# A change to a kernel

A Trainium2 kernel in raw Bass. Each change is traced through the code before it is run; then its result is given, and at the end why.

## The inputs

The reference program's inputs, by name, type and shape:

~~~text
x: float32 [4, 512, 512]
ctx_2048: float32 [4, 64, 512]
mask_BxSxS2_ff0: float32 [4, 512, 64]
g_xattn: float32 [2]
g_ffn: float32 [2]
L0_xattn_wq: float32 [512, 2048]
L0_xattn_wk: float32 [512, 512]
L0_xattn_wv: float32 [512, 512]
L0_xattn_wo: float32 [2048, 512]
L0_xattn_wk_ctx: float32 [512, 512]
L0_xattn_wv_ctx: float32 [512, 512]
L0_xattn_q_norm_w: float32 [128]
L0_xattn_k_norm_w: float32 [128]
L0_ffn_gate_w: float32 [16, 512]
L0_ffn_w_gate: float32 [16, 512, 352]
L0_ffn_w_up: float32 [16, 512, 352]
L0_ffn_w_down: float32 [16, 352, 512]
L0_ffn_sw_gate: float32 [512, 704]
L0_ffn_sw_up: float32 [512, 704]
L0_ffn_sw_down: float32 [704, 512]
L1_xattn_wq: float32 [512, 512]
L1_xattn_bq: float32 [512]
L1_xattn_wk: float32 [512, 512]
L1_xattn_bk: float32 [512]
L1_xattn_wv: float32 [512, 512]
L1_xattn_bv: float32 [512]
L1_xattn_wo: float32 [512, 512]
L1_xattn_bo: float32 [512]
L1_ffn_w1: float32 [2048, 512]
L1_ffn_g1: float32 [512]
L1_ffn_w2: float32 [2048, 512]
L1_ffn_g2: float32 [512]
L1_ffn_w3: float32 [512, 2048]
L1_ffn_g3: float32 [2048]
~~~

## The kernel

This version passes the check below. Parts that the changes do not touch are left out, as marked.

~~~python
from contextlib import ExitStack
import numpy as np
import concourse.bass as bass
from concourse import mybir
F32 = mybir.dt.float32
F32R = mybir.dt.float32r
BF16 = mybir.dt.bfloat16
F16 = mybir.dt.float16
I32 = mybir.dt.int32
ALU = mybir.AluOpType
ACT = mybir.ActivationFunctionType
AX = mybir.AxisListType
P = 128
B = 4
L = 512
D = 512
KD = D // P
NT = B * L // P
BT = L // P
T = 64
HD = 128
KVH = 4
GH = 4
KEYS = T + L
E = 16
TOPK = 4
I = 352
# ... lines 28 to 30 left out
H1 = 16
# ... lines 32 to 35 left out
FFN_PIECES = F1 * D // (P * 512)
# ... lines 37 to 40 left out
class Chain:
    def __init__(self, eng, sem):
        self.eng, self.sem, self.before, self.count = eng, sem, 0, 0
    def base(self, before):
        self.before, self.count = before, 0
# ... lines 46 to 48 left out
    def order(self):
        self.eng.wait_ge(self.sem, self.before + self.count)
class Scope:
# ... lines 52 to 57 left out
    def sb(self, name, shape, dt=F32):
        return self.ctx.enter_context(self.nc.sbuf_tensor(f"{self.stage}_{name}", shape, dt))
    def ps(self, name, shape, dt=F32):
        return self.ctx.enter_context(self.nc.psum_tensor(f"{self.stage}_{name}", shape, dt))
    def sem(self, name):
        self.sems.append(self.nc.alloc_semaphore(f"{self.stage}_{name}"))
        return self.sems[-1]
def hold(eng):
    eng.nop(nofuse=True)
def mm3(pe, out, lhs_hi, lhs_lo, rhs_hi, rhs_lo, first, last):
    pe.matmul(out, lhs_hi, rhs_lo, start=first, stop=False)
    pe.matmul(out, lhs_lo, rhs_hi, start=False, stop=False)
    return pe.matmul(out, lhs_hi, rhs_hi, start=False, stop=last)
# ... lines 71 to 92 stand in the diff
    ACT_HEAD, DVE_HEAD = 2, 3
    def live(s, ahead):
# ... lines 95 to 101 stand in the diff
        return i if s == BEGIN else s + ahead if BT <= s + ahead < PERIOD else None
    def bank_order(firsts):
        taken = []
        for s in range(BEGIN, END):
            for name, i in steps(PE_ORDER, s):
# ... lines 107 to 110 left out
                elif name == "R":
# ... lines 112 to 117 left out
    TR_USE = bank_order("PKTZRH")
    def walk(eng, order, do):
# ... lines 120 to 122 left out
    PIECES = 3 * FFN_PIECES
# ... lines 124 to 147 left out
    def loads(part):
        return lambda t: 16 * (2 * (t // PERIOD) + part + 1)
    def until(eng, sem, count, t, m):
        if m is not None:
            assert count(t) > 0
            eng.wait_ge(sem, count(t) + (count(t + PERIOD) - count(t)) * m)
        elif count(t) > 0:
            eng.wait_ge(sem, count(t))
# ... lines 156 to 159 left out
    with ExitStack() as ctx:
        s_ = Scope(nc, ctx, "a0")
        raw = s_.sb("raw", [P, KD, 512])
        whi = s_.sb("whi", [P, 2, KD, 512], F32R)
        wlo = s_.sb("wlo", [P, 2, KD, 512], F32R)
        wkvh = s_.sb("wkvh", [P, KD, 2 * HD], F32R)
        wkvl = s_.sb("wkvl", [P, KD, 2 * HD], F32R)
# ... lines 167 to 173 stand in the diff
        vf = s_.sb("vf", [P, 2, BT + 1, HD])
        xn = s_.sb("xn", [P, 2, D])
        stats, mv = s_.sb("stats", [P, 2, 6]), s_.sb("mv", [P, 2, 2])
        veps, rstd = s_.sb("veps", [P, 2]), s_.sb("rstd", [P, 2])
# ... lines 178 to 184 stand in the diff
        pT = s_.sb("pT", [P, 2, GH * P])
        oth = s_.sb("oth", [P, GH * P], F32R)
        otl = s_.sb("otl", [P, GH * P], F32R)
        ssq, msq, srq = (s_.sb(n, [P, 2, NH]) for n in ("ssq", "msq", "srq"))
        ssc, msc, src = (s_.sb(n, [P, 2, KVH]) for n in ("ssc", "msc", "src"))
        nmax, rs, rec = (s_.sb(n, [P, 2, GH]) for n in ("nmax", "rs", "rec"))
        pw = s_.sb("pw", [P, 2, 512])
        tern = s_.sb("tern", [P, 2, 512], BF16)
        below = s_.sb("below", [P, 512], BF16)
        sabs, thr, nthr = s_.sb("sabs", [P, PIECES]), s_.sb("thr", [P, 3]), s_.sb("nthr", [P, 3])
        mhalf = s_.sb("mhalf", [P, NH])
        heps = s_.sb("heps", [P, NH])
        wrow = sq[:].rearrange("p h d -> p (h d)")[:, 0:2 * HD].rearrange("p (j d) -> p j d", j=2)
        ctx_raw = qa[:].rearrange("p u h d -> p (u h d)")[:, 0:2 * D].rearrange("p (t d) -> p t d", t=2)
        wkv = pw[:].rearrange("p u n -> p (u n)").rearrange("p (k a n) -> p k a n", k=KD, a=2)
        even, odd = (pr[u][:].rearrange("p h n -> p (h n)") for u in range(2))
        ctxT = even[:, 0:2 * D].rearrange("p (k n) -> p k n", k=KD)
        csq = even[:, 2 * D:3 * D].rearrange("p (h d) -> p h d", h=KVH)
# ... lines 203 to 208 stand in the diff
        TR = s_.ps("TR", [P, 2, 512])
        A = s_.ps("A", [P, 2, 512])
        ctx_loaded, tab_loaded, raw_loaded = s_.sem("ctx_loaded"), s_.sem("tab_loaded"), s_.sem("raw_loaded")
# ... lines 212 to 217 stand in the diff
            "x_stats", "x_var", "x_rstd", "xn_ready", "xn_turned", "xT_ready", "gates_ready"))
        whi_ready, wlo_ready, xhi_ready, xlo_ready = (s_.sem(n) for n in ("whi_ready", "wlo_ready", "xhi_ready", "xlo_ready"))
        s_full, o_full, wo_full, q_full, kv_full, ck_full, cv_full = (s_.sem(n) for n in (
# ... lines 221 to 228 left out
        ck_stored, cv_stored, ck_loaded, cv_loaded = (s_.sem(n) for n in ("ck_stored", "cv_stored", "ck_loaded", "cv_loaded"))
        q_sq, q_sum, q_rot, q_ms, q_rs, q_add, q_ready = (s_.sem(n) for n in (
            "q_sq", "q_sum", "q_rot", "q_ms", "q_rs", "q_add", "q_ready"))
        piece_loaded = [s_.sem(f"piece_loaded{u}") for u in range(2)]
        tern_stored = [s_.sem(f"tern_stored{u}") for u in range(2)]
        piece_used, below_ready, total_ready, total_stored, total_loaded, mean_ready = (s_.sem(n) for n in (
            "piece_used", "below_ready", "total_ready", "total_stored", "total_loaded", "mean_ready"))
# ... lines 236 to 245 left out
        with nc.Block() as block:
            @block.sync
            def _(sp):
                def load_pair(g, dst, first_in, second_in, sem):
                    for a, src in enumerate((first_in, second_in)):
                        sp.dma_start(dst[:, :, a], src[:, bass.ds(g * HD, HD)].rearrange("(k p) n -> p k n", p=P)).then_inc(sem, 16)
                def load_q(g):
                    sp.dma_start(raw[:], wq_in[:, bass.ds(g * GH * HD, GH * HD)].rearrange("(k p) n -> p k n", p=P)).then_inc(raw_loaded, 16)
                def load_o(g):
                    sp.dma_start(raw[:], wo_in[bass.ds(g * GH * HD, GH * HD), :].rearrange("(k p) n -> p k n", p=P)).then_inc(raw_loaded, 16)
# ... lines 256 to 261 left out
                def store_tern(n):
                    sp.dma_start(tern_piece(n // FFN_PIECES, n % FFN_PIECES), tern[:, n % 2]).then_inc(tern_stored[n % 2], 16)
                def load_x(b):
                    sp.dma_start(x[:, b * BT:(b + 1) * BT], x_in[b].rearrange("(t p) d -> p t d", p=P)).then_inc(x_loaded[b], 16)
                def load_keys(n):
                    rows_of = slice(n % B * T, (n % B + 1) * T)
                    sp.dma_start(kT[:, n % 2, 0:T], kctx_dram[n // B, :, rows_of]).then_inc(ck_loaded, 16)
                def load_values(n):
                    rows_of = slice(n % B * T, (n % B + 1) * T)
                    sp.dma_start(vf[0:T, n % 2, 0], vctx_dram[rows_of, n // B * HD:(n // B + 1) * HD]).then_inc(cv_loaded, 16)
                def store_keys(c):
                    sp.wait_ge(ck_copied, c + 1)
                    sp.dma_start(kctx_dram.rearrange("h d n -> d h n")[:, :, c * P:(c + 1) * P], kcT[:, c]).then_inc(ck_stored, 16)
                def store_values(c):
                    sp.wait_ge(cv_copied, c + 1)
                    sp.dma_start(vctx_dram[c * P:(c + 1) * P], vc[:, c]).then_inc(cv_stored, 16)
                sp.dma_start(ident[:], consts["ident"]).then_inc(ident_loaded, 16)
                load_x(0)
# ... lines 280 to 308 stand in the diff
                store_values(1)
                sp.wait_ge(ck_stored, 32)
                sp.wait_ge(cv_stored, 32)
                for s in range(SLOTS):
                    g = s // PERIOD + 1
                    if s % BT == 1 and live(s, BT - 1):
# ... lines 315 to 317 left out
                        load_keys(t // BT)
                        load_values(t // BT)
                    if g < KVH:
                        if s % PERIOD == 3:
                            sp.wait_ge(wlo_ready, 8 * g)
                            load_q(g)
                        if s % PERIOD == PERIOD - 4:
                            load_pair(g, wkv, wk_in, wv_in, wkv_loaded)
                        if s % PERIOD == PERIOD - 1:
                            sp.wait_ge(kvl_ready, g + 1)
                            fetch_piece(HELD[g])
                            fetch_piece(HELD[g] + 1)
                        if s % PERIOD == PERIOD - 2:
                            sp.wait_ge(wlo_ready, 8 * g + 4)
                            load_o(g)
                    for i in range(3):
                        if (s, i) in SUMS:
                            n = SUMS[s, i]
                            sp.wait_ge(piece_used, n + 1)
                            if n + 2 < PIECES:
                                load_piece(n + 2)
                        if (s, i) in TERNS:
                            n = TERNS[s, i]
                            sp.wait_ge(piece_used, PIECES + n + 1)
                            store_tern(n)
                            load_piece(PIECES + n + 2)
                    if s == TOTAL_SLOT:
# ... lines 345 to 347 left out
                        sp.dma_start(pw[:, 0, 0:3 * P], total_dram.rearrange("p j -> (p j)").partition_broadcast(P)).then_inc(total_loaded, 16)
                        sp.wait_ge(mean_ready, 1)
                        load_piece(PIECES)
                        load_piece(PIECES + 1)
                sp.wait_ge(tri_loaded, 16)
                for u in range(2):
                    sp.wait_ge(tern_stored[u], 16 * (PIECES // 2))
            @block.scalar
            def _(act):
                act.wait_ge(ident_loaded, 16)
                act.activation(ident_b[:], ident[:], ACT.Copy).then_inc(half_ready, 1)
                def do(name, i, s, m):
                    if name == "z":
                        act.wait_ge(ctx_turned, i + 1)
                        act.activation(ctxT[:, :, i * P:(i + 1) * P], TR[:, TR_USE["Z", i, 0][0]].rearrange("p (k t) -> p k t", k=KD),
                                       ACT.Copy).then_inc(ctx_copied, 1)
                    if name == "r" and row(s, 5, i) is not None:
                        t = row(s, 5, i)
                        act.wait_ge(xn_turned, t + 1)
                        act.activation(xT[:, :, tok(t)], TR[:, TR_USE["R", t, 0][0]].rearrange("p (k t) -> p k t", k=KD),
                                       ACT.Copy).then_inc(xT_ready, 1)
                    if name == "u" and (s == BEGIN or s % PERIOD == PERIOD - 3):
                        t = 0 if s == BEGIN else s + 3
                        if live(t, 0):
                            act.wait_ge(wkv_loaded, 32 * (t // PERIOD + 1))
                            until(act, kv_full, tile, t - 1, m)
                            act.activation(wkvh[:], wkv.rearrange("p k a n -> p k (a n)"), ACT.Copy).then_inc(kvh_ready, 1)
                    if name == "c":
# ... lines 376 to 378 left out
                        act.activation(csq, A[:, A_USE["C", i, 0][0]].rearrange("p (h d) -> p h d", h=KVH), ACT.Square).then_inc(ck_sq, 1)
                    if name == "h":
                        act.wait_ge(ck_turned, i + 1)
                        act.activation(kcT[:, i], TR[:, TR_USE["H", i, 0][0]].rearrange("p (h n) -> p h n", h=KVH), ACT.Copy).then_inc(ck_copied, 1)
                    if name == "d":
                        act.wait_ge(cv_full, i + 1)
                        act.activation(vc[:, i], A[:, A_USE["G", i, 0][0]], ACT.Copy).then_inc(cv_copied, 1)
# ... lines 386 to 394 stand in the diff
                            for k in range(KD):
                                act.activation(whi[:, part, k], raw[:, k], ACT.Copy).then_inc(whi_ready, 1)
                    if name == "j" and (s, i) in SUMS:
                        k = SUMS[s, i]
                        act.wait_ge(piece_loaded[k % 2], 16 * (k // 2 + 1))
                        act.activation(tern[:, k % 2], pw[:, k % 2], ACT.Abs, accum_out=sabs[:, k:k + 1]).then_inc(piece_used, 1)
                    if name == "x" and live(s, 3):
                        t = s + 3
                        until(act, q_full, tile, t - 2, m)
                        if t < PERIOD:
                            act.wait_ge(xT_ready, t + 1)
                        act.activation(xch[:, t % 2], xT[:, :, tok(t)], ACT.Copy).then_inc(xhi_ready, 1)
                    if name == "e" and live(s, 0):
                        until(act, s_max, head(i), s, m)
                        if s == 1 and i == 0:
                            act.wait_ge(ck_stored, 32)
# ... lines 411 to 418 left out
                    if name == "g" and live(s, -1):
                        t = s - 1
                        until(act, p_turned, turn(i), t, m)
                        act.activation(pT[0:rows(i), i % 2], TR[0:rows(i), TR_USE["P", t, i][0]], ACT.Copy).then_inc(pT_ready, 1)
                    if name == "o" and live(s, -1):
                        t = s - 1
                        until(act, o_full, tile, t, m)
                        act.activation(oth[:], A[:, A_USE["V", t, 0][0]], ACT.Copy).then_inc(o_hi, 1)
                    if name == "k" and live(s, 1):
                        t = s + 1
                        until(act, k_turned, tile, t, m)
                        act.activation(kT[:, par(t), key_cols(t)], TR[:, TR_USE["K", t, 0][0], 0:P], ACT.Copy).then_inc(kT_ready, 1)
                    if name == "t" and live(s, 1):
                        t = s + 1
                        until(act, q_turned, tile, t, m)
                        act.activation(qT[:, t % 2], TR[:, TR_USE["T", t, 0][0]], ACT.Copy).then_inc(qT_ready, 1)
                    if name == "v" and live(s, 2):
# ... lines 436 to 440 left out
                        act.activation(vf[:, par(t), 1 + t % BT], bank[:, HD:2 * HD], ACT.Copy).then_inc(kv_act, 1)
                    if name == "f" and live(s, 2):
                        t = s + 2
                        until(act, q_full, tile, t, m)
                        if t == 0:
                            act.wait_ge(tab_ready, 4 + 2 * (1 + BT))
# ... lines 447 to 450 left out
            def _(ve):
                ve.memset(mhalf[:], -0.5).then_inc(tab_ready, 1)
                ve.memset(heps[:], HD * 1e-6).then_inc(tab_ready, 1)
                def do(name, i, s, m):
                    if name == "A" and row(s, 6, i) is not None:
# ... lines 456 to 464 left out
                    if name == "X" and row(s, 5, i) is not None:
                        t = row(s, 5, i)
                        u = t % 2
                        ve.wait_ge(x_rstd, t + 1)
# ... lines 469 to 485 stand in the diff
                        ve.tensor_reduce(ssc[:, i], csq, AX.X, ALU.add).then_inc(ck_sum, 1)
                        ve.tensor_tensor(kc[:, i], A[:, A_USE["C", i, 0][0]].rearrange("p (h d) -> p h d", h=KVH),
                                         kw[:].unsqueeze(1).broadcast_to([P, KVH, HD]), ALU.mult).then_inc(ck_done, 1)
                    if name == "M" and live(s, 0):
                        until(ve, s_full, head(i), s, m)
                        ve.tensor_reduce(nmax[:, s % 2, i:i + 1], pair(s, i), AX.X, ALU.max, negate=True).then_inc(s_max, 1)
                    if name == "j" and s == TOTAL_SLOT and i == 0:
                        ve.wait_ge(piece_used, PIECES)
                        ve.tensor_reduce(thr[:], sabs[:].rearrange("p (j o) -> p j o", j=3), AX.X, ALU.add).then_inc(total_ready, 1)
                    if name == "j" and s == TOTAL_SLOT + 1 and i == 0:
                        ve.wait_ge(total_loaded, 16)
                        ve.tensor_reduce(mean[:], pw[:, 0, 0:3 * P].rearrange("p (q j) -> p j q", j=3), AX.X, ALU.add).then_inc(mean_ready, 1)
# ... lines 498 to 502 left out
                        ve.wait_ge(mean_ready, 4)
                    if name == "j" and (s, i) in TERNS:
                        n = TERNS[s, i]
                        k, j, u = PIECES + n, n // FFN_PIECES, n % 2
                        ve.wait_ge(piece_loaded[u], 16 * (k // 2 + 1))
                        ve.tensor_scalar(below[:], pw[:, u], nthr[:, j:j + 1], None, ALU.is_lt).then_inc(below_ready, 1)
                        ve.wait_ge(below_ready, n + 1)
                        if n > 1:
                            ve.wait_ge(tern_stored[u], 16 * (n // 2))
                        ve.scalar_tensor_tensor(tern[:, u], pw[:, u], thr[:, j:j + 1], below[:], ALU.is_gt, ALU.subtract).then_inc(piece_used, 1)
# ... lines 513 to 519 left out
                    if name == "D" and live(s, -2):
# ... lines 521 to 524 left out
                        xi = x[:, t % PERIOD]
                        ve.scalar_tensor_tensor(xi, A[:, A_USE["W", t, 0][0]], gates[:, 0:1], xi, ALU.mult, ALU.add).then_inc(wo_done, 1)
                    if name == "B" and live(s, -1):
                        t = s - 1
                        until(ve, o_hi, tile, t, m)
                        ve.tensor_tensor(otl[:], A[:, A_USE["V", t, 0][0]], oth[:].bitcast(F32), ALU.subtract).then_inc(o_lo, 1)
                    if name == "v" and live(s, 2):
                        t = s + 2
# ... lines 533 to 540 stand in the diff
                        t = s + 2
                        bank = A[:, A_USE["q", t, 0][0]]
                        until(ve, q_sq, tile, t, m)
# ... lines 544 to 551 stand in the diff
            @block.gpsimd
            def _(pool):
                pool.wait_ge(tab_ready, 2)
                def do(name, i, s, m):
                    if name == "r" and row(s, 6, i) is not None:
# ... lines 557 to 565 stand in the diff
                                pool.tensor_tensor(wlo[:, part, k], raw[:, k], whi[:, part, k].bitcast(F32),
                                                   ALU.subtract).then_inc(wlo_ready, 1)
                    if name == "x" and live(s, 3):
                        t = s + 3
                        until(pool, xhi_ready, tile, t, m)
                        pool.tensor_tensor(xcl[:, t % 2], xT[:, :, tok(t)], xch[:, t % 2].bitcast(F32), ALU.subtract).then_inc(xlo_ready, 1)
                    if name == "q" and live(s, 1):
                        t = s + 1
                        until(pool, q_sum, tile, t, m)
                        pool.tensor_tensor(msq[:, t % 2], ssq[:, t % 2], heps[:], ALU.add).then_inc(q_ms, 1)
                        until(pool, q_ms, tile, t, m)
# ... lines 577 to 583 stand in the diff
                                           ALU.mult).then_inc(q_ready, 1)
                    if name == "p" and live(s, 0):
# ... lines 586 to 593 stand in the diff
                    if name == "c":
                        pool.wait_ge(ck_sum, i + 1)
# ... lines 596 to 600 left out
                        pool.tensor_tensor(kc[:, i], kc[:, i], src[:, i].unsqueeze(2).broadcast_to([P, KVH, HD]), ALU.mult).then_inc(ck_ready, 1)
                walk(pool, POOL_ORDER, do)
            @block.tensor
            def _(pe):
# ... lines 605 to 607 left out
                def bank_of_A(name, t, s, m):
# ... lines 609 to 613 left out
                    return A[:, bank]
                def bank_of_TR(name, t, i, s, m):
                    bank, before = TR_USE[name, t, i]
                    if before is not None:
                        sem, count = {"P": (pT_ready, turn(before[2])), "T": (qT_ready, tile), "K": (kT_ready, tile),
                                      "Z": (ctx_copied, tile), "R": (xT_ready, tile), "H": (ck_copied, tile)}[before[0]]
                        until(pe, sem, count, before[1], m)
                    return TR[:, bank]
                def do(name, i, s, m):
                    if name == "Z":
                        pe.wait_ge(ctx_loaded, 16)
                        bank = bank_of_TR("Z", i, 0, s, m)
                        for k in range(KD):
                            last = pe.transpose(bank[:, k * P:(k + 1) * P], ctx_raw[:, i, k * P:(k + 1) * P], ident[:])
                        last.then_inc(ctx_turned, 1)
                    if name == "C":
                        pe.wait_ge(wkc_loaded, 16)
                        pe.wait_ge(ctx_copied, i + 1)
                        bank = bank_of_A("C", i, s, m)
                        for k in range(KD):
                            last = pe.matmul(bank, ctxT[:, k, i * P:(i + 1) * P], wkc[:, k], start=k == 0, stop=k == KD - 1)
                        last.then_inc(ck_full, 1)
                    if name == "G":
                        pe.wait_ge(wvc_loaded, 16 * KD)
                        bank = bank_of_A("G", i, s, m)
                        for k in range(KD):
                            last = pe.matmul(bank, ctxT[:, k, i * P:(i + 1) * P], wvc[k], start=k == 0, stop=k == KD - 1)
                        last.then_inc(cv_full, 1)
                    if name == "H":
                        pe.wait_ge(ck_ready, i + 1)
                        bank = bank_of_TR("H", i, 0, s, m)
                        for h in range(KVH):
                            last = pe.transpose(bank[:, h * P:(h + 1) * P], kc[:, i, h], ident[:])
                        last.then_inc(ck_turned, 1)
                    if name == "R" and row(s, 5, i) is not None:
                        t = row(s, 5, i)
                        pe.wait_ge(xn_ready, t + 1)
                        bank = bank_of_TR("R", t, 0, s, m)
# ... lines 652 to 659 left out
                    if name == "S":
                        if i == 0:
                            until(pe, qT_ready, tile, t, m)
# ... lines 663 to 669 stand in the diff
                        for lo, hi in pieces:
                            pe.matmul(bank[:, lo:hi], qT[:, t % 2, hq], kT[:, par(t), lo:hi], start=True, stop=hi < nk)
                        pe.matmul(bank[:, nk - P:nk], ident_b[:], causal[:], start=False, stop=True).then_inc(s_full, 1)
                    if name == "W":
# ... lines 674 to 676 left out
                        if t % PERIOD == 0:
                            until(pe, wlo_ready, chunk(1, i), t, m)
                        bank, hq = A[:, A_USE["W", t, 0][0]], slice(i * P, (i + 1) * P)
                        last = mm3(pe, bank, oth[:, hq], otl[:, hq], whi[:, 1, i], wlo[:, 1, i], i == 0, i == GH - 1)
                        if i == GH - 1:
                            last.then_inc(wo_full, 1)
                    if name == "k":
                        if i == 0:
                            bank_of_A("k", t, s, m)
                            until(pe, xlo_ready, tile, t, m)
                            if t % PERIOD == 0:
                                pe.wait_ge(kvl_ready, t // PERIOD + 1)
# ... lines 689 to 702 left out
                    if name == "P":
# ... lines 704 to 708 left out
                        c0 = 0 if i == 0 else T + P * (i - 1)
# ... lines 710 to 723 left out
                    if name == "K":
                        until(pe, q_ready, tile, t, m)
                        bank = bank_of_TR("K", t, 0, s, m)
                        pe.transpose(bank[:, 0:P], qa[:, t % 2, GH], ident[:]).then_inc(k_turned, 1)
# ... lines 728 to 734 left out
def ffn0_front_stage(nc, x, ident, tri, gates, gate_in, consts, sg_in, su_in, sd_in, ex_raw, ex_loaded, ex_weights,
# ... lines 736 to 742 left out
    NS = CAP // P
# ... lines 744 to 746 left out
    with ExitStack() as ctx:
# ... lines 748 to 769 left out
        lg, pm, mask, rank, valid, part, pos, eq, tmp, wgt = (s.sb(q, [P, NT, E]) for q in (
# ... lines 771 to 791 left out
        R = s.ps("R", [P, 512])
# ... lines 793 to 809 left out
        with nc.Block() as block:
            @block.sync
            def _(sp):
# ... lines 813 to 816 left out
                sp.dma_start(numbers[:], consts["numbers"].partition_broadcast(P)).then_inc(r_loaded, 16)
                sp.dma_start(spare[:], consts["spare"]).then_inc(r_loaded, 16)
# ... lines 819 to 1189 left out
def experts_stage(nc, ident, xn_dram, y_dram, wg_in, wu_in, wd_in, raw, loaded, ids, slot_weight, xg, gathered, eo, added, load_next):
    IT = [(0, 128), (128, 128), (256, 96)]
    NI = len(IT)
    NS = CAP // P
# ... lines 1194 to 1197 left out
    with ExitStack() as ctx:
# ... lines 1199 to 1206 left out
        TR = s.ps("TR", [P, NS, 512])
# ... lines 1208 to 1365 left out
def attention1_setup_stage(nc, ident, gates, ctx_raw, raw, bk, bv, bq, gbo, mask_in, wT, sq, gsw, mask, kbd, vbd, x, y_dram, added,
                           att_loaded, x_loaded, mean, at):
    SCALE = float(np.float32(1.0 / np.sqrt(D1)))
    with ExitStack() as ctx:
        s = Scope(nc, ctx, "b")
        ctxT = s.sb("ctxT", [P, KD, B * T])
        kvT = s.sb("kvT", [P, 2, KD, D])
        amax = s.sb("amax", [P, 2, KD])
        sw = s.sb("sw", [P, 2, KD])
# ... lines 1375 to 1381 left out
        TR = s.ps("TR", [P, 2, 512])
# ... lines 1383 to 1524 left out
def attention1_stage(nc, x, x_loaded, ident, wT, sq, bq, gsw, gbo, mask, kbd, vbd, prefetch):
    PE_ORDER = "S0 U0 P0 Q0 P1 T0 Y0 V0 K0 V1"
    ACT_ORDER = "q0 t0 i0 t1 c0 v0 k0 e0 O0"
    DVE_ORDER = "b0 D0 o0 M0 x0 Y0 N0 m0"
    POOL_ORDER = "B0 s0 p0 A0"
# ... lines 1530 to 1542 left out
        s_ = Scope(nc, ctx, "a1")
# ... lines 1544 to 1794 left out
def ffn1_stage(nc, x, ident, gates, g12, g3, w12T, w3T, at, out):
    PE_ORDER = "P0 P1 U0 P2 U1 P3 T0 Y0"
    ACT_ORDER = "r0 s0 r1 s1 c0 z0 q0 z1 s2 q1 z2 s3 v0 z3 a0"
    DVE_ORDER = "M0 X0 b0 g0 m0 g1 R0 g2 R1 g3 H0 x0 H1"
    POOL_ORDER = "h0 y0 h1 y1 h2 h3 t0 p0"
# ... lines 1800 to 1812 left out
    with ExitStack() as ctx:
        s_ = Scope(nc, ctx, "f")
# ... lines 1815 to 1846 left out
        def part(c):
# ... lines 1848 to 1969 left out
                        ve.tensor_scalar(xqT[:, u].rearrange("p k t -> p (k t)"), TB[:, TB_USE["T", s, 0] % 2], BIG, None,
                                         ALU.subtract).then_inc(xq_copied, 1)
# ... lines 1972 to 2037 left out
def build(nc, a, consts, out):
    with ExitStack() as ctx:
        def sb(scope, name, shape, dt=F32):
            return scope.enter_context(nc.sbuf_tensor(name, shape, dt))
# ... lines 2042 to 2062 left out
        with ExitStack() as layer:
            RAW, OUT = [P, 2, 2 * KD * I + EXPERT_TILES * D], [P, 2, CAP // P, D]
            with nc.sbuf_tensor("expert_out", OUT, F32, side="right") as eo, nc.sbuf_tensor("expert_raw", RAW, F32, side="right") as raw:
# ... lines 2066 to 2086 left out
            bridge.enter_context(nc.sbuf_tensor("expert_out_kept", OUT, F32, side="right"))
            layer.enter_context(nc.sbuf_tensor("expert_raw_kept", RAW, F32, side="right"))
            experts_stage(nc, ident, xn_dram, y_dram, *weights, raw, loaded, ids, slot_weight, xg, gathered, eo, added, load_attention1)
        with ExitStack() as weights:
            with ExitStack() as att:
# ... lines 2092 to 2103 left out
                g3 = weights.enter_context(nc.sbuf_tensor("g3", [P, F1], F32, side="right"))
# ... lines 2105 to 2114 left out
def host_constants():
# ... lines 2116 to 2120 left out
    NS = CAP // P
# ... lines 2122 to 2135 left out
def kernel(**inputs):
# ... lines 2137 to 2139 left out
    arrays, aps, consts = {}, {}, {}
    for name, value in inputs.items():
# ... lines 2142 to 2144 left out
        aps[name] = nc.dram_tensor(key, value.shape, mybir.dt.from_np(value.dtype), kind="ExternalInput").ap()
    for name, value in host_constants().items():
        key = f"const_{name}_dram"
        arrays[key] = value
        consts[name] = nc.dram_tensor(key, value.shape, mybir.dt.from_np(value.dtype), kind="ExternalInput").ap()
# ... lines 2150 to 2154 left out
~~~

## The check

Each version is built for the chip and then run in the instruction-level simulator with its race detector on. The run must end, and the outputs must be finite and agree with the reference within bounds. A version can fail by a data race, a semaphore race, a deadlock, NaN or inf, wrong values, a read of memory that it has not written, or a refusal by the build. The simulator fills memory that was never written with NaN and refuses most reads of bytes that still belong to an earlier tile. The race detector takes semaphore waits and drains, with what follows from them, as order. Queue order serves between TensorE's matmuls and transposes, except in the row-tile case below; on another engine it does not order a compute instruction's write after an earlier compute instruction's read, whatever the distance. It also counts as data races, when nothing orders them, two engines on one PSUM bank and 32-partition quadrant, reads included; two matmuls from different row tiles of one tiling mode into one bank and quadrant; and two Pool instructions in which different Q7 cores both read or both write the same 16 partitions, the cores being counted from each operand's start partition. A wait on an engine's compute instruction covers its earlier compute instructions. Most reads of SBUF or PSUM bytes last written under another tensor's name are refused, padding included.

## Change 1, to the kernel above

~~~diff
--- before.py
+++ after.py
@@ -71,22 +71,26 @@
 def attention0_stage(nc, x, ident, tri, gates, xT, x_in, ctx_in, wq_in, wk_in, wv_in, wo_in, wkc_in, wvc_in, qw_in, kw_in, g_xattn, g_ffn,
                      consts, kctx_dram, vctx_dram, ffn_in, tern_dram, total_dram, mean):
     PE_ORDER = {-3: "Z0 Z1 R0 R1 R2 R3 C0 C1",
-                -2: "k0 k1 H0 q0 q1 q2 q3 H1",
-                -1: "k0 k1 G0 R K T q0 q1 q2 q3 G1",
-                0: "S0 W0 W1 S1 W2 W3 P0 k0 S2 R k1 P1 V0 q0 P2 V1 S3 P3 K V2 q1 T P4 V3 q2 V4 q3",
-                1: "S0 W0 W1 S1 W2 W3 P0 k0 S2 R k1 P1 V0 S3 K q0 T V1 q1 q2 q3",
-                2: "S0 W0 W1 S1 W2 W3 P0 k0 S2 R k1 P1 V0 q0 S3 P2 V1 K q1 T V2 q2 q3",
-                3: "S0 W0 W1 S1 W2 W3 P0 k0 S2 R k1 P1 V0 q0 P2 V1 S3 P3 K V2 q1 T V3 q2 q3"}
-    ACT_ORDER = {-3: "z0 z1 r0 r1 r2 r3 x u c0",
-                 -2: "w c1 x v h0 f h1",
-                 -1: "x v d0 r k t f y d1",
-                 0: "w x e0 j0 e1 g0 j1 e2 v r g1 n g2 j2 e3 g3 k t g4 o f",
-                 1: "x e0 j0 e1 g0 j1 e2 v r g1 n j2 e3 k t o f u",
-                 2: "w x e0 j0 e1 g0 j1 e2 v r g1 n j2 e3 g2 k t o f",
-                 3: "x e0 j0 e1 g0 j1 e2 v r g1 n g2 j2 e3 g3 k t o f"}
-    DVE_SLOT = "M0 M1 N0 D X j0 M2 N1 v N2 j1 M3 N3 B E A"
-    DVE_ORDER = {-3: "A0 A1 X0 A2 X1 A3 X2 X3 t c0 c1", -2: "v E A", -1: "v X E A", 0: DVE_SLOT, 1: DVE_SLOT, 2: DVE_SLOT, 3: DVE_SLOT}
-    POOL_ORDER = {-3: "r0 r1 r2 r3 x u c0", -2: "w c1 x r", -1: "x q r", 0: "w x q p0 p1 r", 1: "x q p0 p1 r u", 2: "w x q p0 p1 r", 3: "x q p0 p1 r"}
+                -2: "k0 k1 q0 q1 H0 q2 q3 H1",
+                -1: "k0 k1 G0 K T R q0 q1 q2 q3",
+                "first": "S0 S1 k0 k1 G1 S2 R q0 S3 q1 K T q2 q3",
+                0: "S0 W0 W1 S1 W2 W3 P0 k0 k1 S2 R P1 V0 q0 P2 V1 S3 P3 K V2 q1 T P4 V3 q2 V4 q3",
+                1: "S0 W0 W1 S1 W2 W3 P0 k0 k1 S2 R P1 V0 S3 K q0 T V1 q1 q2 q3",
+                2: "S0 W0 W1 S1 W2 W3 P0 k0 k1 S2 R P1 V0 q0 S3 P2 V1 K q1 T V2 q2 q3",
+                3: "S0 W0 W1 S1 W2 W3 P0 k0 k1 S2 R P1 V0 q0 P2 V1 S3 P3 K V2 q1 T V3 q2 q3"}
+    ACT_ORDER = {-3: "z0 z1 r0 r1 r2 r3 x u w c0",
+                 -2: "c1 x v h0 f h1",
+                 -1: "x v d0 k t r f y",
+                 "first": "x e0 e1 v d1 r e2 n e3 k t f",
+                 0: "x e0 j0 e1 g0 j1 v e2 r g1 n g2 j2 e3 g3 k t g4 o f",
+                 1: "x e0 j0 e1 g0 j1 v u e2 r g1 n w j2 e3 k t o f",
+                 2: "w x e0 j0 e1 g0 j1 v e2 r g1 n j2 e3 g2 k t o f",
+                 3: "x e0 j0 e1 g0 j1 v e2 r g1 n g2 j2 e3 g3 k t o f"}
+    DVE_SLOT = "M0 M1 N0 D X v M2 N1 N2 j0 j1 M3 N3 B E A"
+    DVE_ORDER = {-3: "A0 A1 X0 A2 X1 A3 X2 X3 b u c0 t c1", -2: "v E A", -1: "v X E A", "first": DVE_SLOT,
+                 0: DVE_SLOT, 1: DVE_SLOT, 2: DVE_SLOT, 3: DVE_SLOT}
+    POOL_ORDER = {-3: "r0 r1 r2 r3 x w c0", -2: "x c1 r", -1: "q x r", "first": "x q p0 p1 r",
+                  0: "x q p0 p1 r", 1: "x q p0 u p1 w r", 2: "w q x p0 p1 r", 3: "x q p0 p1 r"}
     SLOTS, PERIOD = KVH * B * BT, B * BT
     BEGIN, END = -3, SLOTS + 2
     NH = GH + 1
@@ -95,7 +99,7 @@
         return 0 <= s + ahead < SLOTS
     AHEAD = {"S": 0, "W": -2, "k": 2, "P": -1, "V": -1, "K": 1, "T": 1, "q": 2, "R": 5}
     def steps(order, s):
-        return [(word[0], int(word[1:] or 0)) for word in order[s if s < 0 else s % BT].split()]
+        return [(word[0], int(word[1:] or 0)) for word in order[s if s < 0 else s % BT if s > 0 else "first"].split()]
     def batch_next(s):
         return s - s % BT + BT
     def row(s, ahead, i):
@@ -167,7 +171,7 @@
         cw = {n: s_.sb(f"cos_{n}", [P, BT, HD]) for n in "qk"}
         sw = {n: s_.sb(f"sin_{n}", [P, BT, 2, HD // 2]) for n in "qk"}
         kw = s_.sb("kw", [P, HD])
-        causal_in, causal = s_.sb("causal_f32", [P, P]), s_.sb("causal", [P, P], BF16)
+        causal = s_.sb("causal", [P, P], BF16)
         ident_b = s_.sb("ident_b", [P, P], BF16)
         xch = s_.sb("xch", [P, 2, KD, P], F32R)
         xcl = s_.sb("xcl", [P, 2, KD, P], F32R)
@@ -178,7 +182,7 @@
         graw = s_.sb("graw", [P, 2, 2])
         kT = s_.sb("kT", [P, 2, KEYS])
         qa = s_.sb("qa", [P, 2, NH, HD])
-        qb = s_.sb("qb", [P, NH, HD])
+        qb = s_.sb("qb", [P, 2, NH, HD])
         sq = s_.sb("sq", [P, NH, HD])
         qT = s_.sb("qT", [P, 2, GH * P])
         pr = [s_.sb("pr_even", [P, GH, KEYS - P]), s_.sb("pr_odd", [P, GH, KEYS])]
@@ -203,6 +207,7 @@
         wkc = odd[:, 0:KD * D].rearrange("p (k n) -> p k n", k=KD)
         wvc = (pT[:, 0], pT[:, 1], vf[:, 1, 0:KVH].rearrange("p j d -> p (j d)"), kT[:, 1, 0:D])
         kc = qT[:].rearrange("p t (h d) -> p t h d", h=KVH)
+        causal_in = kT[:, 0, KEYS - P:KEYS]
         kcT = odd[:, 0:2 * D].rearrange("p (t h n) -> p t h n", t=2, h=KVH)
         vc = odd[:, 2 * D:4 * D].rearrange("p (t n) -> p t n", t=2)
         S = s_.ps("S", [P, 4, 512])
@@ -212,6 +217,7 @@
         kvh_ready, kvl_ready = s_.sem("kvh_ready"), s_.sem("kvl_ready")
         wkv_loaded, wkc_loaded, wvc_loaded = s_.sem("wkv_loaded"), s_.sem("wkc_loaded"), s_.sem("wvc_loaded")
         ctx_turned, ctx_copied, tab_ready, half_ready = (s_.sem(n) for n in ("ctx_turned", "ctx_copied", "tab_ready", "half_ready"))
+        kw_loaded = s_.sem("kw_loaded")
         ident_loaded, causal_loaded, gates_loaded, tri_loaded = (s_.sem(n) for n in ("ident_loaded", "causal_loaded", "gates_loaded", "tri_loaded"))
         x_loaded = [s_.sem(f"x_loaded{b}") for b in range(B)]
         x_stats, x_var, x_rstd, xn_ready, xn_turned, xT_ready, gates_ready = (s_.sem(n) for n in (
@@ -280,29 +286,28 @@
                 sp.dma_start(ctx_raw, ctx_in.rearrange("b t d -> (b t) d").rearrange("(t p) d -> p t d", p=P)).then_inc(ctx_loaded, 16)
                 sp.dma_start(wkc, wkc_in.rearrange("(k p) n -> p k n", p=P)).then_inc(wkc_loaded, 16)
                 load_q(0)
-                sp.dma_start(wrow[:, 1], kw_in.partition_broadcast(P)).then_inc(tab_loaded, 16)
                 load_pair(0, wkv, wk_in, wv_in, wkv_loaded)
+                sp.dma_start(wrow[:, 1], kw_in.partition_broadcast(P)).then_inc(kw_loaded, 16)
                 sp.dma_start(wrow[:, 0], qw_in.partition_broadcast(P)).then_inc(tab_loaded, 16)
-                for n in "kq":
-                    sp.dma_start(cw[n][:], consts["cos"].rearrange("(t p) d -> p t d", p=P)).then_inc(tab_loaded, 16)
-                    sp.dma_start(sw[n][:], consts["sin"].rearrange("(t p) (s d) -> p t s d", p=P, s=2)).then_inc(tab_loaded, 16)
+                sp.dma_start(cw["q"][:], consts["cos"].rearrange("(t p) d -> p t d", p=P)).then_inc(tab_loaded, 16)
+                sp.dma_start(sw["q"][:], consts["sin"].rearrange("(t p) (s d) -> p t s d", p=P, s=2)).then_inc(tab_loaded, 16)
+                sp.dma_start(causal_in, consts["causal"]).then_inc(causal_loaded, 16)
                 for k in range(KD):
                     sp.dma_start(wvc[k], wvc_in[k * P:(k + 1) * P]).then_inc(wvc_loaded, 16)
-                sp.dma_start(causal_in[:], consts["causal"]).then_inc(causal_loaded, 16)
                 sp.dma_start(graw[:, :, 0], g_xattn.partition_broadcast(P), allow_slow_non_contiguous=True).then_inc(gates_loaded, 16)
                 sp.dma_start(graw[:, :, 1], g_ffn.partition_broadcast(P), allow_slow_non_contiguous=True).then_inc(gates_loaded, 16)
                 for b in range(1, B):
                     load_x(b)
                 sp.dma_start(tri[:], consts["tri"]).then_inc(tri_loaded, 16)
+                sp.wait_ge(wlo_ready, 4)
+                load_o(0)
+                store_keys(0)
+                sp.wait_ge(ck_stored, 16)
+                load_keys(0)
                 sp.wait_ge(kvl_ready, 1)
                 load_piece(0)
                 load_piece(1)
-                store_keys(0)
-                sp.wait_ge(ck_stored, 16)
-                load_keys(0)
                 store_keys(1)
-                sp.wait_ge(wlo_ready, 4)
-                load_o(0)
                 store_values(0)
                 sp.wait_ge(cv_stored, 16)
                 load_values(0)
@@ -386,9 +391,9 @@
                     if name == "y":
                         act.wait_ge(gates_loaded, 32)
                         act.activation(gates[:], graw[:].rearrange("p l s -> p (l s)"), ACT.Tanh).then_inc(gates_ready, 1)
-                    if name == "w" and s % PERIOD in (2, 14):
-                        part = 0 if s % PERIOD == 14 else 1
-                        t = s + (2, -2)[part]
+                    if name == "w" and (s == BEGIN or s % PERIOD in (1, PERIOD - 2)):
+                        part = 1 if s % PERIOD == 1 else 0
+                        t = 0 if s == BEGIN else s + (2, -1)[part]
                         if live(t, 0):
                             until(act, raw_loaded, loads(part), t, m)
                             until(act, (q_full, wo_full)[part], (tile, opened)[part], t - 1, m)
@@ -469,17 +474,22 @@
                         if t > 1:
                             ve.wait_ge(xn_turned, t - 1)
                         ve.tensor_scalar(xn[:, u], x[:, t], mv[:, u, 0:1], rstd[:, u:u + 1], ALU.subtract, ALU.mult).then_inc(xn_ready, 1)
+                    if name == "b":
+                        ve.wait_ge(kw_loaded, 16)
+                        ve.tensor_scalar(kw[:], wrow[:, 1], float(np.sqrt(np.float32(HD))), None, ALU.mult).then_inc(tab_ready, 1)
+                        ve.wait_ge(tab_ready, 3)
+                    if name == "u":
+                        ve.wait_ge(kvh_ready, 1)
+                        ve.tensor_tensor(wkvl[:], wkv.rearrange("p k a n -> p k (a n)"), wkvh[:].bitcast(F32), ALU.subtract).then_inc(kvl_ready, 1)
                     if name == "t":
-                        ve.wait_ge(causal_loaded, 16)
-                        ve.tensor_copy(causal[:], causal_in[:]).then_inc(tab_ready, 1)
-                        ve.wait_ge(tab_loaded, 96)
-                        ve.tensor_scalar(kw[:], wrow[:, 1], float(np.sqrt(np.float32(HD))), None, ALU.mult).then_inc(tab_ready, 1)
-                        ve.wait_ge(tab_ready, 4)
+                        ve.wait_ge(tab_loaded, 48)
                         for q, wr in (("k", kw[:]), ("q", wrow[:, 0])):
-                            ve.tensor_tensor(cw[q][:], cw[q][:], wr.unsqueeze(1).broadcast_to([P, BT, HD]), ALU.mult).then_inc(tab_ready, 1)
+                            ve.tensor_tensor(cw[q][:], cw["q"][:], wr.unsqueeze(1).broadcast_to([P, BT, HD]), ALU.mult).then_inc(tab_ready, 1)
                             swapped = wr.rearrange("p (s d) -> p s d", s=2)[:, ::-1, :]
                             for t in range(BT):
-                                ve.tensor_tensor(sw[q][:, t], sw[q][:, t], swapped, ALU.mult).then_inc(tab_ready, 1)
+                                ve.tensor_tensor(sw[q][:, t], sw["q"][:, t], swapped, ALU.mult).then_inc(tab_ready, 1)
+                        ve.wait_ge(causal_loaded, 16)
+                        ve.tensor_copy(causal[:], causal_in).then_inc(tab_ready, 1)
                         ve.wait_ge(tab_ready, 4 + 2 * (1 + BT))
                     if name == "c":
                         ve.wait_ge(ck_sq, i + 1)
@@ -533,8 +543,8 @@
                         bank = A[:, A_USE["k", t, 0][0]]
                         until(ve, kv_act, tile, t, m)
                         ve.tensor_tensor(qa[:, t % 2, GH], bank[:, 0:HD], cw["k"][:, t % BT], ALU.mult)
-                        until(ve, q_add, tile, t - 1, m)
-                        ve.tensor_tensor(qb[:, GH].rearrange("p (s d) -> p s d", s=2),
+                        until(ve, q_add, tile, t - 2, m)
+                        ve.tensor_tensor(qb[:, t % 2, GH].rearrange("p (s d) -> p s d", s=2),
                                          bank[:, 0:HD].rearrange("p (s d) -> p s d", s=2)[:, ::-1, :],
                                          sw["k"][:, t % BT], ALU.mult).then_inc(kv_done, 1)
                     if name == "E" and live(s, 2):
@@ -544,8 +554,8 @@
                         ve.tensor_reduce(ssq[:, t % 2], sq[:], AX.X, ALU.add).then_inc(q_sum, 1)
                         ve.tensor_tensor(qa[:, t % 2, 0:GH], bank.rearrange("p (h d) -> p h d", h=GH),
                                          cw["q"][:, t % BT:t % BT + 1].broadcast_to([P, GH, HD]), ALU.mult)
-                        until(ve, q_add, tile, t - 1, m)
-                        ve.tensor_tensor(qb[:, 0:GH].rearrange("p h (s d) -> p h s d", s=2),
+                        until(ve, q_add, tile, t - 2, m)
+                        ve.tensor_tensor(qb[:, t % 2, 0:GH].rearrange("p h (s d) -> p h s d", s=2),
                                          bank.rearrange("p (h s d) -> p h s d", h=GH, s=2)[:, :, ::-1, :],
                                          sw["q"][:, t % BT:t % BT + 1].broadcast_to([P, GH, 2, HD // 2]), ALU.mult).then_inc(q_rot, 1)
                 walk(ve, DVE_ORDER, do)
@@ -557,9 +567,9 @@
                         t = row(s, 6, i)
                         pool.wait_ge(x_var, t + 1)
                         pool.tensor_tensor(rstd[:, t % 2:t % 2 + 1], veps[:, t % 2:t % 2 + 1], mhalf[:, 0:1], ALU.pow).then_inc(x_rstd, 1)
-                    if name == "w" and s % PERIOD in (2, 14):
-                        part = 0 if s % PERIOD == 14 else 1
-                        t = s + (2, -2)[part]
+                    if name == "w" and (s == BEGIN or s % PERIOD in (1, PERIOD - 2)):
+                        part = 1 if s % PERIOD == 1 else 0
+                        t = 0 if s == BEGIN else s + (2, -1)[part]
                         if live(t, 0):
                             for k in range(KD):
                                 until(pool, whi_ready, chunk(part, k), t, m)
@@ -577,7 +587,7 @@
                         pool.tensor_tensor(srq[:, t % 2], msq[:, t % 2], mhalf[:], ALU.pow).then_inc(q_rs, 1)
                         until(pool, q_rot, tile, t, m)
                         until(pool, kv_done, tile, t, m)
-                        pool.tensor_tensor(qa[:, t % 2], qa[:, t % 2], qb[:], ALU.add).then_inc(q_add, 1)
+                        pool.tensor_tensor(qa[:, t % 2], qa[:, t % 2], qb[:, t % 2], ALU.add).then_inc(q_add, 1)
                         until(pool, q_add, tile, t, m)
                         until(pool, q_rs, tile, t, m)
                         pool.tensor_tensor(qa[:, t % 2], qa[:, t % 2], srq[:, t % 2].unsqueeze(2).broadcast_to([P, NH, HD]),
@@ -586,8 +596,8 @@
                         until(pool, s_rec, head(i), s, m)
                         pool.tensor_tensor(pr[s % 2][:, i, 0:keys(s)], pr[s % 2][:, i, 0:keys(s)],
                                            rec[:, s % 2, i:i + 1].broadcast_to([P, keys(s)]), ALU.mult).then_inc(p_pool, 1)
-                    if name == "u" and (s == BEGIN or s % PERIOD == PERIOD - 3):
-                        t = 0 if s == BEGIN else s + 3
+                    if name == "u" and s % PERIOD == PERIOD - 3:
+                        t = s + 3
                         if live(t, 0):
                             pool.wait_ge(kvh_ready, t // PERIOD + 1)
                             pool.tensor_tensor(wkvl[:], wkv.rearrange("p k a n -> p k (a n)"), wkvh[:].bitcast(F32), ALU.subtract).then_inc(kvl_ready, 1)
@@ -663,7 +673,7 @@
                             until(pe, kT_ready, tile, t, m)
                             if t % BT == 0:
                                 until(pe, ck_loaded, lambda v: 16 * batch(v), t, m)
-                                pe.wait_ge(tab_ready, 3)
+                                pe.wait_ge(tab_ready, 4 + 2 * (1 + BT))
                         until(pe, s_exp, head(i - 2), t, m)
                         bank, hq, nk = pair(t, i), slice(i * P, (i + 1) * P), keys(t)
                         pieces = [(0, nk)] if nk <= 512 else [(0, SPLIT), (SPLIT, nk)]
~~~

### Trace

1. The hunks in diff order.
   - Order tables: PE, ACT, DVE and Pool words move, and a "first" row is added. DVE slot -3 becomes `X3 b u c0 t c1`. `DVE_SLOT` now has `N2 j0 j1 M3`.
   - `steps`: slot 0 uses "first".
   - `causal_in` loses its tensor and becomes `kT[:, 0, KEYS - P:KEYS]`, columns 448 to 575 of half 0.
   - `qb` gains a parity dimension.
   - New semaphore `kw_loaded`.
   - SP: the kw row moves to `kw_loaded`. Only `cw["q"]` and `sw["q"]` are loaded. `load_o(0)`, `store_keys(0)` and `load_keys(0)` move.
   - ACT and Pool `w`: slots BEGIN, 1 and 14 modulo 16.
   - DVE: new words `b` and `u`; `t` is rewritten over `cw`, `sw`, `causal`.
   - DVE `v`/`E` use `qb[:, t % 2]` with `t - 2`, and the Pool add uses `qb[:, t % 2]`.
   - Pool `u` loses its BEGIN case.
   - PE `S` waits for `tab_ready` 14.

2. Counts on `tab_ready`. Memsets give 1 and 2, and `b` gives 3. In `t`, each of "k" and "q" gives 1 + BT = 5, so 13, and the causal copy gives 14. The final wait is 4 + 2*5 = 14. ACT `f` at t = 0 waits 14, PE `S` waits 14, and Pool waits 2. `tab_loaded` now gets wrow 0, cw and sw, 3 * 16 = 48, and the wait is 48. The counts agree.

3. Is `causal_in` free when its DMA lands and when it is reused? `wvc[3]` is `kT[:, 1, 0:D]`, the other half. `load_keys(0)` writes `kT[:, 0, 0:T]`, columns 0 to 63. Columns 448 to 575 are first written by ACT `k` for t = 3 at slot 2. That waits for `k_turned`, behind `q_ready` on Pool, behind `kv_done` from DVE, which is later on DVE than the causal copy. A wait on a DVE compute instruction covers its earlier ones. Closed by `until(act, k_turned, tile, t, m)`. The DMA writes under the name `kT` and the copy reads `kT`, after `causal_loaded` 16.

4. `b`: SP loads `wrow[:, 1]` into `sq` and increments `kw_loaded` by 16. `b` waits for 16, writes `kw`, then waits for `tab_ready` 3, so `c0` and `t` read a finished `kw`. Closed.

5. `u` on DVE: `kvh_ready` 1 comes from ACT `u` at BEGIN, which waits `wkv_loaded` 32. Both operands are SBUF [P, KD, 256]. It increments `kvl_ready` to 1, and Pool makes 2 at slot 13. Can Pool's increment meet the SP or PE wait for 1? Pool waits `kvh_ready` 2, for which ACT waits `wkv_loaded` 64, from a `load_pair(1, ...)` that SP issues in slot 12, after its wait for 1. ACT also waits `kv_full` through t = 15, after PE's wait. Closed.

6. `t` by hand. The waits before the loop are `tab_ready` 3 in `b` and `tab_loaded` 48. First trip, q = "k":
   - `ve.tensor_tensor(cw[q][:], cw["q"][:], wr...)` writes `cw_k` and reads `cos_q`.
   - four times `ve.tensor_tensor(sw[q][:, t], sw["q"][:, t], swapped, ...)` writes `sin_k[t]` and reads `sin_q[t]`.

   Second trip, q = "q":
   - `cw["q"]` is read and written in place.
   - `sw["q"][:, 0]` to `[:, 3]` are read and written in place.

   In the old code the "k" trip touched only `cw["k"]` and `sw["k"]`, each with its own DMA, so the two trips shared no written table. Now the sixth instruction overwrites `cos_q`, which the first one reads. What orders the write after the read?

7. Between the first and sixth instructions there is no `wait_ge`. Each carries `.then_inc(tab_ready, 1)`, but the next DVE wait is `ve.wait_ge(causal_loaded, 16)` after both trips, and the wait for 14 is later still. The check says that queue order on an engine other than TensorE does not order a write after an earlier read, whatever the distance. The same holds for `sin_q[0]`: read by the second instruction and written by the seventh, with none of the waits between. The Trainium skill's VectorE page says the DRAIN after an operation is a start-to-start gap and not a data-visibility fence. It measures the read-after-write case. For this write after a read the check's own rule decides. The values would come out right in queue order, so the fault is the missing order, not a wrong number.

8. Could a wait elsewhere supply the order? `c0` stands before `t` in slot -3, so its `ck_sq` wait precedes both accesses. `c1` comes after `t`. No other engine is asked for anything inside `t`. The suspicion stands: a data race on `cos_q` and `sin_q`, met on every run in the setup slot.

9. `qb` with two halves. DVE `E` for t writes half t % 2 after `until(ve, q_add, tile, t - 2, m)`, and the Pool add that last read that half is t - 2, which increments `q_add`. The Pool operands are both [P, NH, HD]. Closed by the matching `t - 2`. The growth is NH * HD * 4 = 2560 bytes, while `causal_f32` gives back 512. A total cannot be formed from the printed lines.

10. `w`. BEGIN is part 0, t = 0, waiting `raw_loaded` 16. Slot 1 is part 1, t = 0, waiting 32; `load_o(0)` is issued after `wlo_ready` 4, which Pool `w` at BEGIN supplies. PE `W` for t = 0 is in slot 2, after slot 1's `w`. Slot 14 is part 0, t = 16, and `load_q(1)` in slot 3 waits `wlo_ready` 8, met by slot 1. Slot 17 falls in row 1, which has `w`. No cycle appears.

11. SP order. `store_keys(0)` waits `ck_copied` 1, from ACT `h0` in slot -2. `load_keys(0)` follows `ck_stored` 16. `store_values(1)` waits `cv_copied` 2, from ACT `d1` in "first", fed by PE `G1` in "first", which stands ahead of any need for slot 1 keys. No cycle is visible.

12. `j0 j1` now stand side by side on DVE. `below` is one buffer: the second `tensor_scalar` would write it after the first `scalar_tensor_tensor` read it, and `piece_loaded[u]` only reaches back to piece n - 1. Whether one slot holds two `TERNS` entries stands in left-out lines, so this remains a possibility only.

13. Weighing. The certain fault is in `t`: the "q" trip overwrites `cos_q` and `sin_q` while nothing but DVE queue order places it after the "k" trip's reads. It lies in setup code that every run passes, before any output. The forecast is that the race detector reports a write after a read on `cos_q` first. The `below` question ranks behind it and would fall in the same class.

Verdict before the run: it fails with a data race (chance of passing: 5 in 100).

### Result

The version failed with a data race.

~~~text
RaceCondition: Single-core race (core 0)
WRITE(a0_pr_even) without proper synchronization with prior op READ(a0_pr_even) which is PE instruction #118, but this WRITE is only synchronized with PE instructions through #103.
Prior Instruction I-6311 :  PE Matmult wait:S[a0_q_rot]>=2 out=[dt.float32@a0_A_set:[[1024, 128], [1, 512]]] in=[dt.float32@a0_pT_set:[[1024, 128], [1, 512]], dt.float32@a0_pr_even_set+128:[[1792, 128], [1, 128]]] start_tensor_calc=True stop_tensor_calc=False tile_size=(128, 128) tile_position=(0, 0) 
Current Instruction I-469 : ACT Activation wait:S[a0_s_max]>=1 out=[dt.float32@a0_pr_even_set:[[1792, 128], [1, 192]], dt.float32@a0_rs_set:[[8, 128], [1, 1]]] in=[dt.float32@a0_S_set:[[2048, 128], [1, 192]], dt.float32@a0_nmax_set:[[8, 128], [1, 1]], 1, 0] func=ActivationFunctionType.Exp  update:S[a0_s_exp]++1
~~~

## Trying a fix

The message's read is a PE matmul of `pT` against `pr_even` from element 128: `G1` at k = 0, with `wvc[0] = pT[:, 0]` and `ctxT[:, 0, 128:256]`, a view of `pr_even`. The writer is ACT `e0` of slot 0, 192 columns wide. It waits for `s_max` 1, hence `S0`, but PE "first" puts `G1` after `S0 S1 k0 k1`. Formerly `d1` in slot -1 waited for `cv_full` 2 before `e0`; the new row puts `d1` after `e1`. This repair places `e0` after `G1`; a `cv_full` 2 wait there keeps the new order. Two same-engine write-after-read gaps are mended too: steps 6 and 7's tables, and step 12's `below`, where `j0 j1` lost `N2` between them. That one likely matters only if a slot holds two `TERNS`.

~~~diff
--- before.py
+++ after.py
@@ -412,4 +412,6 @@
                     if name == "e" and live(s, 0):
                         until(act, s_max, head(i), s, m)
+                        if s == 0 and i == 0:
+                            act.wait_ge(cv_full, 2)
                         if s == 1 and i == 0:
                             act.wait_ge(ck_stored, 32)
@@ -485,4 +487,5 @@
                         ve.wait_ge(tab_loaded, 48)
                         for q, wr in (("k", kw[:]), ("q", wrow[:, 0])):
+                            ve.wait_ge(tab_ready, 3 if q == "k" else 4 + BT)
                             ve.tensor_tensor(cw[q][:], cw["q"][:], wr.unsqueeze(1).broadcast_to([P, BT, HD]), ALU.mult).then_inc(tab_ready, 1)
                             swapped = wr.rearrange("p (s d) -> p s d", s=2)[:, ::-1, :]
@@ -516,4 +519,5 @@
                         k, j, u = PIECES + n, n // FFN_PIECES, n % 2
                         ve.wait_ge(piece_loaded[u], 16 * (k // 2 + 1))
+                        ve.wait_ge(piece_used, k)
                         ve.tensor_scalar(below[:], pw[:, u], nthr[:, j:j + 1], None, ALU.is_lt).then_inc(below_ready, 1)
                         ve.wait_ge(below_ready, n + 1)
~~~

`cv_full` 2 is raised by the last matmul of `G1`, so its wait covers every read of `ctxT` before `e0` writes. `G1` needs only `S0 S1 k0 k1` and earlier bank releases, none behind `e0`, so no cycle is expected. The table wait is 3 + 1 + BT = 8, and `piece_used` k is PIECES + n, both already issued. No space is added. The remaining risk is another overlap in reordered setup code or in left-out lines that this race hid. Chance of passing: 72 in 100.

The patched version passed the check.

The pass confirms the `pr_even` cause; the version was not run on a chip. The `cv_full` wait cures it, giving up any overlap of `e0` with `S1 k0 k1 G1`. The forecast's "needs only" is false: `G1` also waits for `wvc_loaded`, 16 * KD, which nothing behind `e0` feeds. The `below` wait was not tested alone; its need rests on left-out `TERNS` lines, as the try said.

## Why change 1 failed

The check's rule decides: a wait on an engine's compute instruction covers its earlier compute instructions, not its later ones. The `s_max` count before `e0` follows from `S0`'s `s_full`, so it covers PE only through `S0`. Before the change `G1` also preceded `S0` on PE, so that wait reached it as well as `d1`'s.

A chip can be harmed too: the Trainium skill's overview says engines order themselves only by semaphores, so `G1` could read exponentials as context.

The trace in hindsight. The outcome was reached by a wrong cause. Steps 6 to 8 and 13 blame `cos_q` and `sin_q`. Step 13's "The certain fault is in `t`" is false as a forecast of the report: the failing run had reached `q_rot` 2, which DVE `E` counts after `t`, and it named `pr_even`. The patched version orders the table writes. Step 11 looked at `G1` in "first" only for a cycle and never asked where `ctxT` lives.

Step 12's doubt about `below` rests on left-out lines and was not run by itself; the patched version adds `ve.wait_ge(piece_used, k)`, so it does not have that hazard. Step 12 is also off by one: SP issues the load for piece n after `piece_used` reaches PIECES + n - 1, so `piece_loaded[u]` reaches back only to the `scalar_tensor_tensor` of piece n - 2. Had it reached n - 1, `below` would have been safe.

To carry over. When a step moves later on its engine, list every buffer it reads, aliases included, and check that the next write to those bytes is still ordered after that read.
